# A change to a kernel

A Trainium2 kernel in raw Bass. Each change is traced through the code before it is run; then its result is given, and at the end why.

## The inputs

The reference program's inputs, by name, type and shape:

~~~text
x: int32 [16, 256]
itok_BS_0_15: int32 [16, 256]
itok_BS_0_3: int32 [16, 256]
itok_BS_0_9999: int32 [16, 256]
itok_BS_0_2047: int32 [16, 256]
fside_BS_age_tau: float32 [16, 256]
fside_BS_delays_tau: float32 [16, 256]
L0_tok_word_table: float32 [8000, 192]
L0_tok_modalities_table: float32 [16, 192]
L0_tok_seg_table: float32 [4, 192]
L0_tok_npi_table: float32 [2500, 192]
L0_tok_posi_table: float32 [512, 192]
L0_tok_age_w: float32 [1, 191]
L0_tok_age_b: float32 [191]
L0_tok_age_w0: float32 [1, 1]
L0_tok_age_b0: float32 [1]
L0_tok_delay_w: float32 [1, 191]
L0_tok_delay_b: float32 [191]
L0_tok_delay_w0: float32 [1, 1]
L0_tok_delay_b0: float32 [1]
L0_tok_ln_gamma: float32 [192]
L0_tok_ln_beta: float32 [192]
L0_attn_qkv_w: float32 [576, 192]
L0_attn_qkv_b: float32 [576]
L0_attn_out_w: float32 [192, 192]
L0_attn_out_b: float32 [192]
L0_attn_rel_pos_emb: float32 [33, 16]
L0_ffn_fc1_w: float32 [768, 192]
L0_ffn_fc1_b: float32 [768]
L0_ffn_fc2_w: float32 [192, 768]
L0_ffn_fc2_b: float32 [192]
L0_ffn_gate_pair: float32 [6, 2, 192]
L0_ffn_atom_in_w: float32 [5, 768, 192]
L0_ffn_atom_in_b: float32 [5, 768]
L0_ffn_atom_out_w: float32 [5, 192, 768]
L0_ffn_atom_out_b: float32 [5, 192]
L0_ffn_balance_bias: float32 [6, 2]
~~~

## The kernel

This version passes the check below. Parts that the changes do not touch are left out, as marked.

~~~python
import concourse.bass as bass
# ... lines 2 to 7 stand in the diff
AX = mybir.AxisListType
B, T, D = 16, 256, 192
P = 128
TC = T // P
TILES = B * TC
NH, HD = 12, 16
HG = 4
GRP = NH // HG
ROW = P // HG
REL = 16
NREL = 2 * REL + 1
BLK = 16
NEAR = 3 * BLK
EXT = NEAR + BLK - 1
BPT = P // BLK
KEYS = T + P + 2 * BLK
REL_AT = [BLK + P, BLK]
NEAR_AT = P
HID = 768
HT = HID // P
NTAB = 5
TABLE_ROWS = [8000, 16, 4, 2500, 512]
NCLS, NATOM = 6, 5
SCALE = -HD ** -0.5
EPS_EMB, EPS_LN, EPS_NORM = 1e-12, 1e-5, 1e-12
TURN = 6.283185307179586
TURN_HI = 6.28125
TURN_LO = TURN - TURN_HI
# ... lines 36 to 41 stand in the diff
        self.eng, self.sem, self.n, self.past = eng, sem, 0, 0
    def __call__(self, instruction):
        instruction.then_inc(self.sem, 1)
        self.n += 1
        self.eng.wait_ge(self.sem, self.past + self.n)
    def loop(self, i, steps):
        self.n0, self.steps, self.past = self.n, steps, i * steps
    def done(self, iterations):
        assert self.n - self.n0 == self.steps, (self.n - self.n0, self.steps)
        self.n, self.past = self.n0 + iterations * self.steps, 0
def wait(eng, sem, value):
    if not isinstance(value, int) or value > 0:
        eng.wait_ge(sem, value)
def wait_alone(eng, sem, value, passed):
    if not isinstance(value, int):
        eng.wait_ge(sem, value)
        eng.sem_inc(passed, 1)
    elif value > 0:
        eng.wait_ge(sem, value)
def tower(nc, io):
    with ExitStack() as ctx:
        def sb(name, shape, dt=F32):
            return ctx.enter_context(nc.sbuf_tensor(name, shape, dt))
        def sem(name):
            return ctx.enter_context(nc.semaphore(name))
# ... lines 67 to 71 left out
        ident = sb("ident", [P, P])
        xn = sb("xn", [P, TC, D])
        xT = sb("xT", [P, 2, T])
        ids = sb("ids", [P, NTAB, TILES], I32)
        idf = sb("idf", [P, 2, NTAB, TILES])
# ... lines 77 to 93 stand in the diff
        span = sb("span", [P, 2])
        wq_n = sb("wq_n", [P, 2, D + 1])
        wq = sb("wq", [P, 2, NH * ROW])
        wk = sb("wk", [P, 2, NH, ROW])
        wk_d = sb("wk_d", [P, 2, D])
        wv = sb("wv", [P, 2, D])
        wo = sb("wo", [P, GRP, D])
        rel32 = sb("rel32", [P, NREL])
        relx = sb("relx", [P, EXT])
# ... lines 103 to 114 stand in the diff
        near = sb("near", [P, GRP * TC * KEYS * HG])
        rel = near[:, :].rearrange("p (g c k h) -> p g c k h", g=GRP, c=TC, k=KEYS)
        win = near[:, 0:NATOM * 2 * HID].rearrange("p (a t n) -> p a t n", a=NATOM, t=2)
        ssum = sb("ssum", [P, 2, TC, T])
        smin = sb("smin", [P, 2, TC])
        prob = sb("prob", [P, 2, TC, T])
# ... lines 121 to 131 stand in the diff
        hcls = sb("hcls", [NB, D])
        bout = sb("bout", [P, 2, 2, NCLS])
        gate = sb("gate", [P, 2, NCLS, 2])
# ... lines 135 to 158 stand in the diff
        s = {n: sem(n) for n in (
# ... lines 160 to 169 stand in the diff
        gathered = [sem("gathered_even"), sem("gathered_odd")]
# ... lines 171 to 192 stand in the diff
                main(b, b)
                prepare(b + 1)
            with eng.Fori(1, B // 2 - 1) as i:
# ... lines 196 to 202 left out
        def _(sp):
            def load(dst, name, sm):
                sp.dma_start(dst, io[name]).then_inc(s[sm], 16)
            load(ids[:, :, :], "ids", "ids_in")
            load(tau[:, :, :], "tau", "time_in")
            load(t2v_w[:, :, :], "t2v_w", "time_in")
            load(t2v_b[:, :, :], "t2v_b", "time_in")
            load(gamma[:, :], "gamma", "norm_in")
            load(beta[:, :], "beta", "norm_in")
            for dst, name in ((ident[:, :], "ident"), (g_sel[:, :, :, :], "g_sel"),
                              (g_blk[:, :, :], "g_blk"), (rel_hd[:, :, :], "rel_hd"),
# ... lines 214 to 233 stand in the diff
                    rows = bass.AP(
                        tensor=scratch.tensor,
                        offset=(g * TC * P + a * BLK) * EXT * HG + (BLK - 1) * HG,
                        ap=[[(EXT - 1) * HG, BLK], [P * EXT * HG, TC], [1, NEAR * HG]])
# ... lines 238 to 249 stand in the diff
            h_seq = h[:, :, :].rearrange("p (b c) d -> p b c d", c=TC)
            for n in range(NCLS):
                sp.dma_start(hcls[n * B:(n + 1) * B, :], h_seq[n:n + 1, :, 0, :])\
                    .then_inc(s["cls_in"], 16)
            out = io["out"].rearrange("b (c p) d -> b p c d", p=P)
            with sp.Fori(0, B) as b:
                wait_alone(sp, s["y_ready"], b + 1, s["sp_passed"])
                sp.dma_start(out[bass.ds(b, 1), :, :, :].rearrange("b p c d -> p (b c) d"),
                             h[:, bass.ds(b * TC, TC), :]).then_inc(s["stored"], 16)
            sp.wait_ge(s["stored"], 16 * B)
            sp.wait_ge(s["yc_ready"], 1)
# ... lines 261 to 263 left out
            sp.wait_ge(s["stored"], 16 * (B + NCLS))
        @block.gpsimd
        def _(pool):
            chain = Chain(pool, s["pool_chain"])
            chain(pool.memset(near[:, :], 0.0))
            pool.sem_inc(s["zeroed"], 1)
# ... lines 270 to 275 left out
            pool.sem_inc(s["zeroed"], 1)
            tables = [io["word"], io["modal"], io["seg"], io["npi"], io["posi"]]
            pool.wait_ge(s["idx_ok"], 1)
            with pool.Fori(0, B // 2) as i:
                for r in range(2):
                    b = 2 * i + r
                    wait_alone(pool, s["emb_free"], b + 1, s["pool_passed"])
                    pool.tensor_copy(idx_now[:, r, :, :], idx[:, :, bass.ds(b * TC, TC)])\
                        .then_inc(s["idx_staged"], 1)
                    wait_alone(pool, s["idx_staged"], b + 1, s["pool_passed"])
                    for c in range(TC):
                        for j in range(NTAB):
                            pool.indirect_dma_start(
                                out=emb[:, r, c, j, :], out_offset=None, in_=tables[j],
# ... lines 290 to 313 stand in the diff
            with act.Fori(0, B // 2) as i:
                for r in range(2):
                    b = 2 * i + r
                    act.wait_ge(s["angles"], b + 1)
                    act.activation(emb[:, r, :, NTAB:NTAB + 2, D - 1:D], angle[:, :, :, D - 1:D],
                                   ACT.Copy)
                    act.activation(emb[:, r, :, NTAB:NTAB + 2, 0:D - 1],
                                   angle[:, :, :, 0:D - 1], ACT.Sin).then_inc(s["sines"], 1)
            def root(k):
                act.wait_ge(s["root"], k)
                act.activation(st[:, 1, :], st[:, 0, :], ACT.Sqrt).then_inc(s["root_ready"], 1)
# ... lines 325 to 342 stand in the diff
                        .then_inc(s["xT_ready"], 1)
                if before and k == 0:
# ... lines 345 to 358 stand in the diff
                    act.activation(v_new[:, :, :].rearrange("p c d -> p (c d)"),
                                   psum[:, XB, 0:TC * D], ACT.Copy).then_inc(s["v_ready"], 1)
            def outputs(b, g):
                act.wait_ge(s["o_psum"], b * GRP + g + 1)
                wait(act, s["oT_ready"], b * GRP + g)
                act.activation(o_sb[:, :], psum[:, OB, 0:T], ACT.Copy).then_inc(s["o_ready"], 1)
            phase_b(act, slot)
            root(3)
            act.preload_act_table(ACT.Gelu)
            def transposed(b):
                act.wait_ge(s["xT_psum"], B + b + 1)
                act.activation(xT[:, 0, :], psum[:, 6, 0:T], ACT.Copy)
                act.activation(xT[0:LAST, 1, :], psum[0:LAST, 6, T:2 * T], ACT.Copy)\
                    .then_inc(s["xT_ready"], 1)
            def gelus(b, r):
                for j in range(3):
                    act.wait_ge(s["f_psum"], b * 3 + j + 1)
                    if j == 0:
                        wait(act, s["y_psum"], b - 1)
# ... lines 378 to 380 left out
            for j in range(3):
                act.wait_ge(s["hid_psum"], j + 1)
                act.activation(hidT[:, 2 * j:2 * j + 2, :, :, :]
                               .rearrange("p t r n b -> p (t r n b)"),
                               psum[:, j, 0:4 * NB], ACT.Gelu).then_inc(s["hid_ready"], 1)
# ... lines 386 to 393 left out
        def _(dve):
# ... lines 395 to 409 left out
            body = chain
            with dve.Fori(0, B // 2) as i:
                chain.loop(i, 2 * 6)
                for r in range(2):
# ... lines 414 to 433 left out
                    dve.wait_ge(gathered[r], (i + 1) * 16 * TC * NTAB)
                    rows = h[:, bass.ds(b * TC, TC), :]
# ... lines 436 to 462 left out
            def normalise(dst, b):
                for c in range(TC):
                    tile = bass.ds(b * TC + c, 1)
                    last = dve.tensor_scalar(dst[c], h[:, tile, :], mean[:, tile],
                                             rstd[:, tile], ALU.subtract, ALU.mult)
                return last
            deviations(EPS_EMB, 1)
            dve.wait_ge(s["norm_in"], 32)
            with dve.Fori(0, B) as b:
                chain.loop(b, 3)
                rows = h[:, bass.ds(b * TC, TC), :]
                chain(normalise([h[:, bass.ds(b * TC + c, 1), :] for c in range(TC)], b))
                chain(dve.tensor_tensor(rows, rows, gamma[:, None, :].to_broadcast([P, TC, D]),
                                        ALU.mult))
                chain(dve.tensor_tensor(rows, rows, beta[:, None, :].to_broadcast([P, TC, D]),
                                        ALU.add))
                for c in range(TC):
                    last = dve.bn_stats(bn6[:, bass.ds(b * TC + c, 1), :],
                                        h[:, bass.ds(b * TC + c, 1), :])
                last.then_inc(s["h_ready"], 1)
# ... lines 483 to 489 stand in the diff
                last = dve.tensor_scalar(g_sel[:, t, :, HD:ROW],
                                         g_blk[:, t, :, None].to_broadcast([P, NH, ROW - HD]),
                                         span[:, t:t + 1], None, ALU.mult)
            last.then_inc(s["g_ready"], 1)
            dve.wait_ge(s["zeroed"], 2)
            dve.tensor_copy(wk[:, :, :, 0:HD],
                            wk_d[:, :, :].rearrange("p t (h d) -> p t h d", d=HD))\
                .then_inc(s["wk_ready"], 1)
# ... lines 498 to 501 left out
            chain(dve.tensor_scalar(relx[:, :], relx[:, :], rel32[:, 0:1], None, ALU.subtract))
            for k in range(HG):
                last = dve.tensor_scalar(rel_bd[:, :, k], relx[:, :], hmask[:, k:k + 1], None,
                                         ALU.mult)
            last.then_inc(s["relbd_ready"], 1)
            dve.wait_ge(s["wq_psum"], 1)
            dve.memset(wq[:, 1, :], 0.0)
# ... lines 509 to 515 stand in the diff
                    if hg == 0:
                        dve.wait_ge(rel_in[g], (b + n // NH + 1) * N_RD)
                    wait(dve, s["p_ready"], unit - 1)
                    wait_alone(dve, s["s_psum"], unit + 1, s["dve_passed"])
                    for c in range(TC):
                        last = dve.tensor_tensor_reduce(
                            ssum[:, n % 2, c, :], psum[:, S0 + n % 2, c * T:(c + 1) * T],
# ... lines 523 to 547 stand in the diff
                    for c in range(TC):
# ... lines 549 to 571 stand in the diff
            dve.wait_ge(s["ffn_in"], 48)
            def prepare(b):
                wait(dve, s["xT_psum"], B + b)
                normalise([xn[:, c, :] for c in range(TC)], b).then_inc(s["xn_ready"], 1)
                dve.wait_ge(s["xT_ready"], B + b + 1)
                dve.tensor_copy(clsT[:, 0, :, bass.ds(b, 1)], xT[:, 0, 0:NCLS, None])
                dve.tensor_copy(clsT[0:LAST, 1, :, bass.ds(b, 1)], xT[0:LAST, 1, 0:NCLS, None])\
                    .then_inc(s["sq_ready"], 1)
            def results(b, r):
                rows = h[:, bass.ds(b * TC, TC), :]
                dve.wait_ge(s["cls_in"], 16 * NCLS)
# ... lines 583 to 660 left out
            for t, n in ((0, P), (1, LAST)):
                last = dve.tensor_tensor(
                    ycT[0:n, t, :].rearrange("p (n b) -> p n b", b=B),
                    cand[0:n, t, 0, :, :], cand[0:n, t, 1, :, :], ALU.add)
            last.then_inc(s["cand_ready"], 1)
            dve.wait_ge(s["yc_psum"], 1)
            dve.tensor_tensor(hcls[:, :], psum[0:NB, 6, 0:D], hcls[:, :], ALU.add)\
                .then_inc(s["yc_ready"], 1)
# ... lines 669 to 675 stand in the diff
                    last = mm(psum[0:hi - lo, bank, 0:NH * ROW], wq_n[:, t, lo:hi],
                              g_sel[:, t, :, :].rearrange("p h r -> p (h r)"),
                              start=t == 0, stop=t == 1)
            last.then_inc(s["wq_psum"], 1)
            pe.wait_ge(s["wq_ready"], 1)
# ... lines 681 to 702 stand in the diff
                                psum[:, T0 + k % 2, t * T + c * P:t * T + (c + 1) * P],
                                prob[:, k % 2, c, t * P:(t + 1) * P], ident[:, :])
# ... lines 705 to 718 stand in the diff
                        nc.tensor.transpose(psum[:, XB, c * P:(c + 1) * P], xn[:, c, 0:P],
                                            ident[:, :])
# ... lines 721 to 753 stand in the diff
                    for c in range(TC):
                        last = mm(psum[:, RB, c * EXT * HG:(c + 1) * EXT * HG],
                                  qT[:, g, c * P:(c + 1) * P],
# ... lines 757 to 763 stand in the diff
                            last = mm(psum[:, XB, c * D:(c + 1) * D], xT[:, t, c * P:(c + 1) * P],
# ... lines 765 to 784 stand in the diff
                pe.wait_ge(s["xn_ready"], B + b + 1)
                wait(pe, s["sq_ready"], b)
                for c in range(TC):
                    nc.tensor.transpose(psum[:, 6, c * P:(c + 1) * P], xn[:, c, 0:P], ident[:, :])
                    last = nc.tensor.transpose(psum[0:LAST, 6, T + c * P:T + (c + 1) * P],
                                               xn[:, c, P:D], ident[:, :])
                last.then_inc(s["xT_psum"], 1)
                pe.wait_ge(s["xT_ready"], B + b + 1)
                for j in range(3):
                    wait(pe, s["f_ready"], (b - 2) * 3 + j + 1)
# ... lines 795 to 800 left out
            def second(b, r):
                pe.wait_ge(s["f_ready"], b * 3 + 3)
                wait(pe, s["y_ready"], b)
# ... lines 804 to 822 left out
            pe.wait_ge(s["wout_in"], 16)
# ... lines 824 to 862 left out
def kernel(**inputs):
# ... lines 864 to 868 left out
    at = {k[len("L0_attn_"):]: v for k, v in a.items() if k.startswith("L0_attn_")}
# ... lines 870 to 872 left out
    def rows(v):
# ... lines 874 to 879 left out
    def spread(v):
        full = np.zeros((GRP, HG, ROW) + v.shape[1:], v.dtype)
        full[:, :, :HD] = v.reshape((GRP, HG, HD) + v.shape[1:])
        return full.reshape((GRP, P) + v.shape[1:]).swapaxes(0, 1)
    part, tok = np.arange(P), np.arange(T)
    qkv_w, qkv_b = at["qkv_w"], at["qkv_b"]
    wo = spread(at["out_w"].T).copy()
# ... lines 887 to 900 stand in the diff
        "tau": np.stack([by_tile(a["fside_BS_age_tau"]), by_tile(a["fside_BS_delays_tau"])], 1),
        "t2v_w": rows(np.stack([np.concatenate([t["age_w"][0], t["age_w0"][0]]),
                                np.concatenate([t["delay_w"][0], t["delay_w0"][0]])])),
        "t2v_b": rows(np.stack([np.concatenate([t["age_b"], t["age_b0"]]),
                                np.concatenate([t["delay_b"], t["delay_b0"]])])),
        "gamma": rows(t["ln_gamma"]), "beta": rows(t["ln_beta"]),
        "word": t["word_table"], "modal": t["modalities_table"], "seg": t["seg_table"],
        "npi": t["npi_table"], "posi": t["posi_table"],
        "ident": np.eye(P, dtype=np.float32),
        "g_sel": halves(g_sel), "g_blk": halves(same.astype(np.float32)),
        "rel_hd": halves(np.tile(rel_T, (NH, 1))),
        "wq_n": halves(np.concatenate([qkv_w[0:D], qkv_b[0:D, None]], 1)),
        "wk": halves(qkv_w[D:2 * D].T, qkv_b[None, D:2 * D]),
# ... lines 914 to 920 stand in the diff
        "wout": f["atom_out_w"].transpose(0, 2, 1).reshape(NATOM, HT, P, D).transpose(2, 0, 1, 3),
        "bout": halves(np.stack([f["atom_out_b"][right].T, f["atom_out_b"][left].T], 1)),
        "gate": halves(f["gate_pair"].transpose(2, 0, 1)),
        "bal": rows(f["balance_bias"].T),
        "ones": np.ones((P, P), np.float32),
# ... lines 926 to 934 left out
~~~

## The check

Each version is built for the chip and then run in the instruction-level simulator with its race detector on. The run must end, and the outputs must be finite and agree with the reference within bounds. A version can fail by a data race, a semaphore race, a deadlock, NaN or inf, wrong values, a read of memory that it has not written, or a refusal by the build. The simulator fills memory that was never written with NaN and refuses most reads of bytes that still belong to an earlier tile.

## Change 1, to the kernel above

~~~diff
--- before.py
+++ after.py
@@ -2,6 +2,7 @@
 from concourse import mybir
 from contextlib import ExitStack
 F32 = mybir.dt.float32
+F32R = mybir.dt.float32r
 I32 = mybir.dt.int32
 ALU = mybir.AluOpType
 ACT = mybir.ActivationFunctionType
@@ -36,6 +37,9 @@
 ROUND = 12582912.0
 HALF_TURN = 3.1415925
 BIG = 3.0e38
+STACK = 3 * ROW
+MASK = -(1 << 12)
+DVE_COPIES = 3
 LAST = D - P
 class Chain:
     def __init__(self, eng, sem):
@@ -77,17 +81,18 @@
         idx = sb("idx", [P, NTAB, TILES], I32)
         idx_now = sb("idx_now", [P, 2, NTAB, TC], I32)
         tau = sb("tau", [P, 2, TILES])
-        t2v_w = sb("t2v_w", [P, 2, D])
-        t2v_b = sb("t2v_b", [P, 2, D])
-        gamma = sb("gamma", [P, D])
-        beta = sb("beta", [P, D])
-        early = sb("early", [P, 9 * 2 * 2 * D])
+        with ExitStack() as again:
+            shared = again.enter_context(nc.sbuf_tensor("shared", [P, 2 * 2 * GRP * HG * T], F32))
+        shared_r = sb("shared_r", [P, 2 * 2 * GRP * HG * T], F32R)
         n_emb = 2 * TC * (NTAB + 2) * D
-        emb = early[:, 0:n_emb].rearrange("p (r c j d) -> p r c j d", r=2, c=TC, j=NTAB + 2)
-        angle = early[:, n_emb:n_emb + 2 * TC * D].rearrange("p (c w d) -> p c w d", c=TC, w=2)
-        turns = early[:, n_emb + 2 * TC * D:n_emb + 4 * TC * D]\
+        emb = shared[:, 0:n_emb].rearrange("p (r c j d) -> p r c j d", r=2, c=TC, j=NTAB + 2)
+        angle = shared[:, n_emb:n_emb + 2 * TC * D].rearrange("p (c w d) -> p c w d", c=TC, w=2)
+        turns = shared[:, n_emb + 2 * TC * D:n_emb + 4 * TC * D]\
             .rearrange("p (c w d) -> p c w d", c=TC, w=2)
-        wout = early[:, 0:NATOM * HT * D].rearrange("p (a t d) -> p a t d", a=NATOM, t=HT)
+        at = n_emb + 4 * TC * D
+        t2v_w, t2v_b = (shared[:, at + x * D:at + (x + 2) * D].rearrange("p (w d) -> p w d", w=2)
+                        for x in (0, 2))
+        gamma, beta = (shared[:, at + x * D:at + (x + 1) * D] for x in (4, 5))
         g_sel = sb("g_sel", [P, 2, NH, ROW])
         g_blk = sb("g_blk", [P, 2, NH])
         rel_hd = sb("rel_hd", [P, 2, NREL])
@@ -103,12 +108,15 @@
         rel_bd = sb("rel_bd", [P, EXT, HG])
         hmask = sb("hmask", [P, HG])
         q_mask = sb("q_mask", [P, T])
-        k_ind = sb("k_ind", [P, T])
-        sel_sum = sb("sel_sum", [P, P])
+        k_ind = sb("k_ind", [STACK, T])
         qT = sb("qT", [P, GRP, T])
-        kT = sb("kT", [P, GRP, T])
-        mid = sb("mid", [P, GRP * HG * T])
-        qm = mid[:, :].rearrange("p (g h t) -> p g h t", g=GRP, h=HG)
+        q_hi = sb("q_hi", [P, GRP, T])
+        q_lo = sb("q_lo", [P, GRP, T])
+        k_hi = sb("k_hi", [P, GRP, T])
+        k_lo = sb("k_lo", [P, GRP, T])
+        (sQ, sK), (sQ_r, sK_r) = (
+            [x[0:STACK, :].rearrange("p (r x g h t) -> p r x g h t", r=2, x=2, g=GRP, h=HG)
+             [:, :, side, :, :, :] for side in range(2)] for x in (shared, shared_r))
         v_new = sb("v_new", [P, TC, D])
         v1 = sb("v1", [P, TC, NH, ROW])
         r_sb = sb("r_sb", [P, GRP, TC, EXT * HG])
@@ -121,11 +129,11 @@
         late = sb("late", [P, GRP * HG * 2 * T])
         pT = late[:, :].rearrange("p (g h s t) -> p g h s t", g=GRP, h=HG, s=2)
         gT = late[:, 0:2 * HT * T].rearrange("p (r n t) -> p r n t", r=2, n=HT)
+        rsum = sb("rsum", [P, GRP, TC, HG])
+        rinv = sb("rinv", [P, TC, HG])
+        rinvs = sb("rinvs", [P, TC, HG, ROW])
         o_sb = sb("o_sb", [P, T])
-        o_inv = sb("o_inv", [P, T])
         oT = sb("oT", [P, GRP, T])
-        w1 = sb("w1", [P, 2, HID])
-        w2 = sb("w2", [P, HT, D])
         b2 = sb("b2", [P, D])
         NB = NCLS * B
         clsT = sb("clsT", [P, 2, NCLS, B])
@@ -135,24 +143,27 @@
         bal = sb("bal", [P, 2, NCLS])
         ones = sb("ones", [P, P])
         taken = [0]
-        def from_mid(*shape):
+        def late_part(*shape):
             n = 1
             for x in shape:
                 n *= x
-            part = mid[:, taken[0]:taken[0] + n]
+            part = shared[:, taken[0]:taken[0] + n]
             taken[0] += n
             names = "abcd"[:len(shape)]
             return part.rearrange(f"p ({' '.join(names)}) -> p {' '.join(names)}",
                                   **dict(zip(names, shape)))
-        hidT = from_mid(HT, 2, NCLS, B)
-        sq = from_mid(2, NB + 2 * NCLS)
-        prod = from_mid(2, 2, NCLS, B)
-        nrm = from_mid(3, NB + 2 * NCLS)
-        lg = from_mid(2, NCLS, B)
-        mx = from_mid(NCLS, B)
-        den = from_mid(NCLS, B)
-        first = from_mid(NCLS, B)
-        cand = from_mid(2, 2, NCLS, B)
+        w1 = late_part(2, HID)
+        w2 = late_part(HT, D)
+        wout = late_part(NATOM, HT, D)
+        hidT = late_part(HT, 2, NCLS, B)
+        sq = late_part(2, NB + 2 * NCLS)
+        prod = late_part(2, 2, NCLS, B)
+        nrm = late_part(3, NB + 2 * NCLS)
+        lg = late_part(2, NCLS, B)
+        mx = late_part(NCLS, B)
+        den = late_part(NCLS, B)
+        first = late_part(NCLS, B)
+        cand = late_part(2, 2, NCLS, B)
         ycT = sb("ycT", [P, 2, NB])
         psum = ctx.enter_context(nc.psum_tensor("psum", [P, 8, 512], F32))
         scratch = nc.dram_tensor("rel_terms", [GRP, TC, P, EXT * HG], F32).ap()
@@ -160,10 +171,10 @@
             "ids_in", "time_in", "norm_in", "attn_in", "ffn_in", "gate_in", "wout_in", "win_in",
             "dve_chain", "pool_chain", "dve_passed", "pool_passed", "sp_passed", "idx_ok", "idx_staged", "emb_free", "angles",
             "sines", "h_ready", "deviation", "zeroed",
-            "g_ready", "wq_psum", "wq_ready", "wk_ready", "relbd_ready",
-            "xn_ready", "xT_psum", "xT_ready", "qk_psum", "qk_ready", "qm_ready", "r_psum",
+            "g_ready", "wq_psum", "wq_ready", "wk_ready", "relbd_ready", "ind_ready", "parts_ready", "pT_act", "pT_dve", "inverse",
+            "xn_ready", "xT_psum", "xT_ready", "qk_psum", "qk_ready", "r_psum",
             "r_ready", "v_psum", "v_ready", "v1_ready", "s_psum", "s_min", "p_ready", "pT_psum",
-            "pT_ready", "o_psum", "o_ready", "sum_psum", "oT_ready", "out_psum", "h2_ready",
+            "o_psum", "o_ready", "oT_ready", "out_psum", "h2_ready",
             "f_psum", "f_ready", "y_psum", "y_ready", "stored", "cls_in",
             "sq_ready", "norms_psum", "root", "root_ready", "gates", "exps", "weights",
             "hid_psum", "hid_ready", "cand_psum", "cand_ready", "yc_psum", "yc_ready")}
@@ -171,22 +182,40 @@
         r_stored = [sem(f"r_stored{g}") for g in range(GRP)]
         rel_in = [sem(f"rel_in{g}") for g in range(GRP)]
         N_RD = 16 * BPT
+        q_in = [sem(f"q_in{k}") for k in range(HG)]
+        k_in = [sem(f"k_in{k}") for k in range(HG)]
+        N_ATTN = 12
+        R_SLOTS = (3, 6, 10)
+        QK = {7: 0, 9: 1, 11: 2, 1: 3, 2: 4, 3: 5}
+        QK_OF = [("q", 0), ("q", 1), ("k", 0), ("k", 1), ("q", 2), ("k", 2)]
         block = ctx.enter_context(nc.Block())
         S0, T0, OB, XB, QB, RB = 0, 2, 4, 5, 6, 7
         def phase_b(eng, slot, before_loop=None):
-            def body(b, now, before, ahead):
+            def body(b, r, now, before, ahead, ahead2):
                 for k in range(NH):
-                    slot(b, k, now, before, ahead)
-            body(-1, False, False, True)
-            body(0, True, False, True)
-            with eng.Fori(1, B - 1) as b:
+                    slot(b, r, k, now, before, ahead, ahead2)
+            body(-2, 0, False, False, False, True)
+            body(-1, 1, False, False, True, True)
+            body(0, 0, True, False, True, True)
+            with eng.Fori(0, B // 2 - 2) as i:
                 if before_loop:
-                    before_loop(b - 1)
-                body(b, True, True, True)
+                    before_loop(i)
+                for r in range(2):
+                    body(2 * i + r + 1, 1 - r, True, True, True, True)
             if before_loop:
                 before_loop(None)
-            body(B - 1, True, True, False)
-            body(B, False, True, False)
+            body(B - 3, 1, True, True, True, True)
+            body(B - 2, 0, True, True, True, False)
+            body(B - 1, 1, True, True, False, False)
+            body(B, 0, False, True, False, False)
+        def copied(eng, b, k):
+            if k < 0:
+                b, k = b - 1, k + NH
+            n, m = k // DVE_COPIES, k % DVE_COPIES
+            if m == DVE_COPIES - 1:
+                wait(eng, s["pT_dve"], b * (NH // DVE_COPIES) + n + 1)
+            else:
+                wait(eng, s["pT_act"], b * (NH - NH // DVE_COPIES) + n * (DVE_COPIES - 1) + m + 1)
         def phase_c(prepare, main, eng):
             prepare(0)
             for b in range(2):
@@ -214,20 +243,18 @@
                               (wq_n[:, :, :], "wq_n"), (wk_d[:, :, :], "wk"), (wv[:, :, :], "wv"),
                               (wo[:, :, :], "wo"), (rel32[:, :], "rel32"), (hmask[:, :], "hmask"),
                               (q_mask[:, :], "q_mask"), (k_ind[:, :], "k_ind"),
-                              (sel_sum[:, :], "sel_sum")):
+                              ):
                 load(dst, name, "attn_in")
-            for dst, name in ((w1[:, :, :], "w1"), (w2[:, :, :], "w2"), (b2[:, :], "b2")):
-                load(dst, name, "ffn_in")
+            load(b2[:, :], "b2", "ffn_in")
             for dst, name in ((bout[:, :, :, :], "bout"), (gate[:, :, :, :], "gate"),
                               (bal[:, :, :], "bal"), (ones[:, :], "ones")):
                 load(dst, name, "gate_in")
-            sp.wait_ge(s["h_ready"], B)
-            load(wout[:, :, :, :], "wout", "wout_in")
-            def near_terms(b, g):
+            def store_terms(b, g):
                 wait_alone(sp, s["r_ready"], b * GRP + g + 1, s["sp_passed"])
                 wait_alone(sp, rel_in[g], b * N_RD, s["sp_passed"])
                 sp.dma_start(scratch[g].rearrange("c p e -> p c e"), r_sb[:, g, :, :])\
                     .then_inc(r_stored[g], 16)
+            def windows(b, g):
                 wait_alone(sp, r_stored[g], (b + 1) * 16, s["sp_passed"])
                 wait_alone(sp, s["s_min"], (b - 1) * NH + HG * (g + 1), s["sp_passed"])
                 for a in range(BPT):
@@ -238,12 +265,32 @@
                     at = NEAR_AT + a * BLK
                     sp.dma_start(rel[a * BLK:(a + 1) * BLK, g, :, at:at + NEAR, :], rows)\
                         .then_inc(rel_in[g], 16)
-            wait(sp, s["zeroed"], 1)
-            for g in range(GRP):
-                near_terms(0, g)
-            with sp.Fori(1, B) as b:
-                for g in range(GRP):
-                    near_terms(b, g)
+            def stack_queries(b, r, k):
+                for n, part in enumerate((q_hi, q_hi, q_lo)):
+                    sp.dma_start(sQ[n * ROW:(n + 1) * ROW, r, :, k, :],
+                                 part[k * ROW:(k + 1) * ROW, :, :]).then_inc(q_in[k], 16)
+            def sequence(b, r):
+                store_terms(b, 0)
+                wait_alone(sp, s["parts_ready"], b + 1, s["sp_passed"])
+                wait_alone(sp, s["s_psum"], (b - 1) * NH, s["sp_passed"])
+                for k in range(HG):
+                    if k == 2:
+                        windows(b, 0)
+                    stack_queries(b, r, k)
+                for g in range(1, GRP):
+                    store_terms(b, g)
+                    windows(b, g)
+            sp.wait_ge(s["zeroed"], 1)
+            sp.wait_ge(s["h_ready"], B)
+            for b in range(2):
+                sequence(b, b)
+            with sp.Fori(1, B // 2) as i:
+                for r in range(2):
+                    sequence(2 * i + r, r)
+            sp.wait_ge(s["s_psum"], B * NH)
+            load(w1[:, :, :], "w1", "ffn_in")
+            load(w2[:, :, :], "w2", "ffn_in")
+            load(wout[:, :, :, :], "wout", "wout_in")
             sp.wait_ge(s["s_min"], B * NH)
             load(win[:, :, :, :], "win", "win_in")
             sp.wait_ge(s["h2_ready"], B)
@@ -290,24 +337,27 @@
                                 in_offset=bass.IndirectOffsetOnAxis(
                                     ap=idx_now[:, r, j, c:c + 1], axis=0))\
                                 .then_inc(gathered[r], 16)
-            def one_head_queries(b):
-                for g in range(GRP):
-                    wait_alone(pool, s["qk_ready"], b * GRP + g + 1, s["pool_passed"])
-                    for k in range(HG):
-                        ins = pool.tensor_scalar(qm[:, g, k, :], qT[:, g, :], hmask[:, k:k + 1],
-                                                 None, ALU.mult)
-                    ins.then_inc(s["qm_ready"], 1)
+            def stack_keys(b, r):
+                wait_alone(pool, s["parts_ready"], b + 1, s["pool_passed"])
+                wait_alone(pool, s["s_psum"], (b - 1) * NH, s["pool_passed"])
+                for k in range(HG):
+                    for n, part in enumerate((k_hi, k_lo, k_hi)):
+                        pool.dma_start(sK[n * ROW:n * ROW + HD, r, :, k, :],
+                                       part[k * ROW:k * ROW + HD, :, :]).then_inc(k_in[k], 16)
             def values(b):
                 pool.wait_ge(s["v_ready"], b + 1)
                 wait_alone(pool, s["o_psum"], b * GRP, s["pool_passed"])
                 pool.tensor_copy(v1[:, :, :, 0:HD],
                                  v_new[:, :, :].rearrange("p c (h d) -> p c h d", d=HD))\
                     .then_inc(s["v1_ready"], 1)
-            one_head_queries(0)
-            values(0)
-            with pool.Fori(1, B) as b:
-                one_head_queries(b)
+            pool.wait_ge(s["ind_ready"], 1)
+            for b in range(2):
+                stack_keys(b, b)
                 values(b)
+            with pool.Fori(1, B // 2) as i:
+                for r in range(2):
+                    stack_keys(2 * i + r, r)
+                    values(2 * i + r)
         @block.scalar
         def _(act):
             act.preload_act_table(ACT.Sin)
@@ -325,18 +375,32 @@
             root(1)
             root(2)
             act.preload_act_table(ACT.Exp)
-            def slot(b, k, now, before, ahead):
+            act.wait_ge(s["attn_in"], 16 * N_ATTN)
+            act.wait_ge(s["h_ready"], B)
+            for r in range(2):
+                last = act.activation(
+                    sK[:, r, :, :, :].rearrange("p g h t -> p (g h) t"),
+                    k_ind[:, None, :].to_broadcast([STACK, NH, T]), ACT.Copy)
+            last.then_inc(s["ind_ready"], 1)
+            def slot(b, r, k, now, before, ahead, ahead2):
                 n = k + 2
                 if now if n < NH else ahead:
-                    unit = b * NH + n
+                    unit, g, hg = b * NH + n, (n % NH) // HG, n % HG
                     act.wait_ge(s["s_min"], unit + 1)
                     wait(act, s["pT_psum"], unit - 1)
                     for c in range(TC):
                         ins = act.activation(prob[:, n % 2, c, :], ssum[:, n % 2, c, :], ACT.Exp,
-                                             bias=smin[:, n % 2, c:c + 1], scale=-1.0)
+                                             bias=smin[:, n % 2, c:c + 1], scale=-1.0,
+                                             accum_out=rsum[:, g, c, hg:hg + 1])
                     ins.then_inc(s["p_ready"], 1)
-                if ahead and k == 1:
-                    u = b + 1
+                if now and k % DVE_COPIES < DVE_COPIES - 1:
+                    act.wait_ge(s["pT_psum"], b * NH + k + 1)
+                    wait(act, s["o_psum"], (b - 1) * GRP + k // HG + 1)
+                    act.activation(pT[:, k // HG, k % HG, :, :]
+                                   .rearrange("p s t -> p (s t)"), psum[:, T0 + k % 2, :],
+                                   ACT.Copy).then_inc(s["pT_act"], 1)
+                if ahead2 and k == 6:
+                    u = b + 2
                     act.wait_ge(s["xT_psum"], u + 1)
                     act.activation(xT[:, 0, :], psum[:, XB, 0:T], ACT.Copy)
                     act.activation(xT[0:LAST, 1, :], psum[0:LAST, XB, T:2 * T], ACT.Copy)\
@@ -345,14 +409,14 @@
                     outputs(b - 1, GRP - 1)
                 if now and k in (4, 8):
                     outputs(b, k // 4 - 1)
-                if ahead and k in (3, 7, 11):
-                    u, g = b + 1, k // 4
+                if ahead and k in R_SLOTS:
+                    u, g = b + 1, R_SLOTS.index(k)
                     act.wait_ge(s["r_psum"], u * GRP + g + 1)
                     wait(act, r_stored[g], u * 16)
                     act.activation(r_sb[:, g, :, :].rearrange("p c e -> p (c e)"),
                                    psum[:, RB, 0:TC * EXT * HG], ACT.Copy)\
                         .then_inc(s["r_ready"], 1)
-                if ahead and k == 4:
+                if ahead and k == 5:
                     u = b + 1
                     act.wait_ge(s["v_psum"], u + 1)
                     wait(act, s["v1_ready"], u)
@@ -483,7 +547,7 @@
             chain.done(B)
             dve.wait_ge(s["h_ready"], B)
             deviations(EPS_LN, 2)
-            dve.wait_ge(s["attn_in"], 16 * 13)
+            dve.wait_ge(s["attn_in"], 16 * N_ATTN)
             chain(dve.tensor_tensor(span[:, :], rel_hd[:, :, NREL - 1], rel_hd[:, :, 0],
                                     ALU.subtract))
             for t in range(2):
@@ -509,7 +573,10 @@
             chain(dve.tensor_copy(wq[:, 0, :], psum[:, S0, 0:NH * ROW]))
             dve.tensor_copy(wq[0:LAST + 1, 1, :], psum[0:LAST + 1, T0, 0:NH * ROW])\
                 .then_inc(s["wq_ready"], 1)
-            def slot(b, k, now, before, ahead):
+            def xn_rows(b):
+                wait(dve, s["xT_psum"], b)
+                normalise([xn[:, c, :] for c in range(TC)], b).then_inc(s["xn_ready"], 1)
+            def slot(b, r, k, now, before, ahead, ahead2):
                 n = k + 2
                 if now if n < NH else ahead:
                     unit, g, hg = b * NH + n, (n % NH) // HG, n % HG
@@ -523,25 +590,26 @@
                             rel[:, g, c, REL_AT[c]:REL_AT[c] + T, hg], 1.0, BIG,
                             ALU.add, ALU.min, smin[:, n % 2, c:c + 1])
                     last.then_inc(s["s_min"], 1)
-                if now:
-                    unit = b * NH + k
-                    dve.wait_ge(s["pT_psum"], unit + 1)
-                    if k % HG == 0:
-                        wait(dve, s["o_psum"], (b - 1) * GRP + k // HG + 1)
+                if now and k % DVE_COPIES == DVE_COPIES - 1:
+                    dve.wait_ge(s["pT_psum"], b * NH + k + 1)
+                    wait(dve, s["o_psum"], (b - 1) * GRP + k // HG + 1)
                     dve.tensor_copy(pT[:, k // HG, k % HG, :, :]
                                     .rearrange("p s t -> p (s t)"), psum[:, T0 + k % 2, :])\
-                        .then_inc(s["pT_ready"], 1)
+                        .then_inc(s["pT_dve"], 1)
                 if before and k == 1:
                     outputs(b - 1, GRP - 1)
                 if now and k in (5, 9):
                     outputs(b, k // 4 - 1)
-                if ahead and k == 0:
-                    wait(dve, s["xT_psum"], b + 1)
-                    normalise([xn[:, c, :] for c in range(TC)], b + 1)\
-                        .then_inc(s["xn_ready"], 1)
-                if before and k == 2:
+                if now and k in (3, 7, 11):
+                    g = k // 4
+                    dve.wait_ge(s["p_ready"], b * NH + HG * (g + 1))
+                    chain(dve.reciprocal(rinv[:, :, :], rsum[:, g, :, :]))
+                    wait(dve, s["o_psum"], b * GRP + g)
+                    dve.tensor_copy(rinvs[:, :, :, :],
+                                    rinv[:, :, :, None].to_broadcast([P, TC, HG, ROW]))                        .then_inc(s["inverse"], 1)
+                if before and k == 3:
                     u = b - 1
-                    dve.wait_ge(s["out_psum"], u + 1)
+                    dve.wait_ge(s["out_psum"], TC * (u + 1))
                     rows = h[:, bass.ds(u * TC, TC), :]
                     chain(dve.tensor_tensor(rows, psum[:, RB, 0:TC * D]
                                             .rearrange("p (c d) -> p c d", c=TC), rows, ALU.add))
@@ -549,23 +617,42 @@
                         last = dve.bn_stats(bn6[:, bass.ds(u * TC + c, 1), :],
                                             h[:, bass.ds(u * TC + c, 1), :])
                     last.then_inc(s["h2_ready"], 1)
-                if ahead and k in (2, 6, 10):
-                    u, g = b + 1, k // 4
-                    dve.wait_ge(s["qk_psum"], u * GRP + g + 1)
-                    dve.tensor_tensor(qT[:, g, :], psum[:, QB, 0:T], q_mask[:, :], ALU.mult)
-                    dve.tensor_tensor(kT[:, g, :], psum[:, QB, T:2 * T], k_ind[:, :], ALU.add)\
-                        .then_inc(s["qk_ready"], 1)
+                if k in QK and (ahead2 if QK[k] < 3 else ahead):
+                    u, n = (b + 2 if QK[k] < 3 else b + 1), QK[k]
+                    what, g = QK_OF[n]
+                    dve.wait_ge(s["qk_psum"], u * len(QK) + n + 1)
+                    new = psum[:, QB, n % 2 * T:(n % 2 + 1) * T]
+                    if what == "q":
+                        dve.tensor_tensor(qT[:, g, :], new, q_mask[:, :], ALU.mult)\
+                            .then_inc(s["qk_ready"], 1)
+                    else:
+                        if g == 0:
+                            for hg in range(HG):
+                                wait(dve, k_in[hg], u * 3 * 16)
+                        chain(dve.tensor_scalar(k_hi[:, g, :].bitcast(I32), new.bitcast(I32),
+                                                MASK, None, ALU.bitwise_and))
+                        dve.tensor_tensor(k_lo[:, g, :], new, k_hi[:, g, :], ALU.subtract)\
+                            .then_inc(s["qk_ready"], 1)
+                    if n == len(QK) - 1:
+                        for hg in range(HG):
+                            wait(dve, q_in[hg], u * 3 * 16)
+                        chain(dve.tensor_scalar(q_hi[:, :, :].bitcast(I32),
+                                                qT[:, :, :].bitcast(I32), MASK, None,
+                                                ALU.bitwise_and))
+                        dve.tensor_tensor(q_lo[:, :, :], qT[:, :, :], q_hi[:, :, :],
+                                          ALU.subtract).then_inc(s["parts_ready"], 1)
+                if ahead2 and k == 4:
+                    xn_rows(b + 2)
             def outputs(b, g):
-                dve.wait_ge(s["sum_psum"], b * GRP + g + 1)
-                chain(dve.reciprocal(o_inv[:, :], psum[:, OB, T:2 * T]))
-                wait(dve, s["out_psum"], b)
-                dve.tensor_tensor(oT[:, g, :], o_sb[:, :], o_inv[:, :], ALU.mult)\
+                dve.wait_ge(s["o_ready"], b * GRP + g + 1)
+                wait(dve, s["out_psum"], TC * b)
+                dve.tensor_tensor(oT[:, g, :], o_sb[:, :], psum[:, OB, T:2 * T], ALU.mult)\
                     .then_inc(s["oT_ready"], 1)
             def loops(i):
                 if i is None:
-                    chain.done(B - 2)
+                    chain.done(B // 2 - 2)
                 else:
-                    chain.loop(i, 3 + 1)
+                    chain.loop(i, 2 * (1 + 2 * GRP + 1))
             phase_b(dve, slot, loops)
             dve.wait_ge(s["h2_ready"], B)
             deviations(EPS_LN, 3)
@@ -669,7 +756,7 @@
         @block.tensor
         def _(pe):
             mm = nc.tensor.matmul
-            pe.wait_ge(s["attn_in"], 16 * 13)
+            pe.wait_ge(s["attn_in"], 16 * N_ATTN)
             pe.wait_ge(s["g_ready"], 1)
             for bank, lo, hi in ((S0, 0, P), (T0, P, D + 1)):
                 for t in range(2):
@@ -681,22 +768,23 @@
             pe.wait_ge(s["wk_ready"], 1)
             pe.wait_ge(s["relbd_ready"], 1)
             pe.wait_ge(s["zeroed"], 2)
-            def slot(b, k, now, before, ahead):
+            def slot(b, r, k, now, before, ahead, ahead2):
                 n = k + 2
                 if now if n < NH else ahead:
                     unit, g, hg = b * NH + n, (n % NH) // HG, n % HG
-                    if hg == 0:
-                        pe.wait_ge(s["qm_ready"], (b + n // NH) * GRP + g + 1)
+                    u, ru = (b, r) if n < NH else (b + 1, 1 - r)
+                    if g == 0:
+                        pe.wait_ge(q_in[hg], (u + 1) * 3 * 16)
+                        pe.wait_ge(k_in[hg], (u + 1) * 3 * 16)
                     wait(pe, s["s_min"], unit - 1)
                     for c in range(TC):
                         last = mm(psum[:, S0 + n % 2, c * T:(c + 1) * T],
-                                  qm[:, g, hg, c * P:(c + 1) * P], kT[:, g, :],
-                                  start=True, stop=True)
+                                  sQ_r[:, ru, g, hg, c * P:(c + 1) * P],
+                                  sK_r[:, ru, g, hg, :], start=True, stop=True)
                     last.then_inc(s["s_psum"], 1)
                 if now:
-                    unit = b * NH + k
-                    pe.wait_ge(s["p_ready"], unit + 1)
-                    wait(pe, s["pT_ready"], unit - 1)
+                    pe.wait_ge(s["p_ready"], b * NH + k + 1)
+                    copied(pe, b, k - 2)
                     for t in range(2):
                         for c in range(TC):
                             last = nc.tensor.transpose(
@@ -705,14 +793,8 @@
                     last.then_inc(s["pT_psum"], 1)
                 if before and k == 0:
                     outputs(b - 1, GRP - 1)
-                if before and k == 1:
-                    row_sums(b - 1, GRP - 1)
-                if now and k in (4, 8):
-                    outputs(b, k // 4 - 1)
-                if now and k in (5, 9):
-                    row_sums(b, k // 4 - 1)
-                if ahead and k == 1:
-                    u = b + 1
+                if ahead2 and k == 6:
+                    u = b + 2
                     pe.wait_ge(s["xn_ready"], u + 1)
                     wait(pe, s["v_ready"], u)
                     for c in range(TC):
@@ -721,33 +803,34 @@
                         last = nc.tensor.transpose(psum[0:LAST, XB, T + c * P:T + (c + 1) * P],
                                                    xn[:, c, P:D], ident[:, :])
                     last.then_inc(s["xT_psum"], 1)
-                if ahead and k in (2, 6, 10):
-                    u, g = b + 1, k // 4
-                    if g == 0:
+                if k in QK and (ahead2 if QK[k] < 3 else ahead):
+                    u, n = (b + 2 if QK[k] < 3 else b + 1), QK[k]
+                    what, g = QK_OF[n]
+                    if n == 0:
                         pe.wait_ge(s["xT_ready"], u + 1)
-                    wait(pe, s["qk_ready"], u * GRP + g)
-                    for q, w in ((0, wq), (1, wk[:, :, :, :].rearrange("p t h r -> p t (h r)"))):
-                        for t in range(2):
-                            last = mm(psum[:, QB, q * T:(q + 1) * T],
-                                      w[:, t, g * P:(g + 1) * P], xT[:, t, :],
-                                      start=t == 0, stop=t == 1)
+                    wait(pe, s["qk_ready"], u * len(QK) + n)
+                    w = wq if what == "q" else wk[:, :, :, :].rearrange("p t h r -> p t (h r)")
+                    for t in range(2):
+                        last = mm(psum[:, QB, n % 2 * T:(n % 2 + 1) * T],
+                                  w[:, t, g * P:(g + 1) * P], xT[:, t, :],
+                                  start=t == 0, stop=t == 1)
                     last.then_inc(s["qk_psum"], 1)
-                if before and k == 2:
-                    u = b - 1
-                    pe.wait_ge(s["oT_ready"], (u + 1) * GRP)
-                    if isinstance(b, int):
-                        wait(pe, s["r_ready"], min(b + 1, B) * GRP)
-                    else:
-                        pe.wait_ge(s["r_ready"], (b + 1) * GRP)
-                    for c in range(TC):
-                        for g in range(GRP):
-                            last = mm(psum[:, RB, c * D:(c + 1) * D],
-                                      oT[:, g, c * P:(c + 1) * P], wo[:, g, :],
-                                      start=g == 0, stop=g == GRP - 1)
+                if before and k in (1, 2):
+                    u, c = b - 1, k - 1
+                    if c == 0:
+                        pe.wait_ge(s["oT_ready"], (u + 1) * GRP)
+                        if isinstance(b, int):
+                            wait(pe, s["r_ready"], min(b + 1, B) * GRP)
+                        else:
+                            pe.wait_ge(s["r_ready"], (b + 1) * GRP)
+                    for g in range(GRP):
+                        last = mm(psum[:, RB, c * D:(c + 1) * D],
+                                  oT[:, g, c * P:(c + 1) * P], wo[:, g, :],
+                                  start=g == 0, stop=g == GRP - 1)
                     last.then_inc(s["out_psum"], 1)
-                if ahead and k in (3, 7, 11):
-                    u, g = b + 1, k // 4
-                    pe.wait_ge(s["qk_ready"], u * GRP + g + 1)
+                if ahead and k in R_SLOTS:
+                    u, g = b + 1, R_SLOTS.index(k)
+                    pe.wait_ge(s["qk_ready"], u * len(QK) + QK_OF.index(("q", g)) + 1)
                     wait(pe, s["r_ready"], u * GRP + g)
                     if before and g == 0:
                         pe.wait_ge(s["h2_ready"], b)
@@ -757,7 +840,9 @@
                                   rel_bd[:, :, :].rearrange("p e h -> p (e h)"),
                                   start=True, stop=True)
                     last.then_inc(s["r_psum"], 1)
-                if ahead and k == 4:
+                if now and k in (4, 8):
+                    outputs(b, k // 4 - 1)
+                if ahead and k == 5:
                     u = b + 1
                     for c in range(TC):
                         for t in range(2):
@@ -765,20 +850,22 @@
                                       wv[:, t, :], start=t == 0, stop=t == 1)
                     last.then_inc(s["v_psum"], 1)
             def outputs(b, g):
-                pe.wait_ge(s["pT_ready"], b * NH + HG * (g + 1))
+                for k in (HG - 2, HG - 1):
+                    copied(pe, b, HG * g + k)
                 if g == 0:
                     pe.wait_ge(s["v1_ready"], b + 1)
                 wait(pe, s["oT_ready"], b * GRP + g)
                 for t in range(2):
                     for k in range(HG):
-                        last = mm(psum[k * ROW:(k + 1) * ROW, OB, 0:T],
-                                  v1[:, t, HG * g + k, :], pT[:, g, k, t, :],
-                                  start=t == 0, stop=t == 1, tile_position=(0, k * ROW))
+                        mm(psum[k * ROW:(k + 1) * ROW, OB, 0:T],
+                           v1[:, t, HG * g + k, :], pT[:, g, k, t, :],
+                           start=t == 0, stop=t == 1, tile_position=(0, k * ROW))
+                pe.wait_ge(s["inverse"], b * GRP + g + 1)
+                for c in range(TC):
+                    last = mm(psum[:, OB, T + c * P:T + (c + 1) * P],
+                              rinvs[:, c, :, :].rearrange("p h r -> p (h r)"), ident[:, :],
+                              start=True, stop=True)
                 last.then_inc(s["o_psum"], 1)
-            def row_sums(b, g):
-                pe.wait_ge(s["o_ready"], b * GRP + g + 1)
-                mm(psum[:, OB, T:2 * T], sel_sum[:, :], o_sb[:, :], start=True, stop=True)\
-                    .then_inc(s["sum_psum"], 1)
             phase_b(pe, slot)
             pe.wait_ge(s["ffn_in"], 48)
             def first(b, r):
@@ -887,14 +974,14 @@
     wo[HD, 0] = at["out_b"]
     rel_T = at["rel_pos_emb"].T
     place = (part % ROW - HD)[:, None]
+    high = (part // ROW != 1)[:, None]
     q_mask = ((place < 0) | (place >= tok // BLK + 2)).astype(np.float32)
-    k_ind = (place == tok // BLK).astype(np.float32)
+    k_ind = (high & (place == tok // BLK)).astype(np.float32)[:STACK]
     heads = (part[:, None] // ROW == np.arange(HG)).astype(np.float32)
     hd = np.arange(2 * P)
     same = (hd[:, None] // HD == np.arange(NH)) * np.float32(SCALE)
     g_sel = np.zeros((2 * P, NH, ROW), np.float32)
     g_sel[:, :, :HD] = same[:, :, None] * (hd[:, None, None] % HD == np.arange(HD))
-    sel_sum = (part[:, None] == part // ROW * ROW + HD).astype(np.float32)
     left, right = [0, 0, 1, 1, 2, 2], [3, 4, 3, 4, 3, 4]
     arrays = {
         "ids": np.stack([by_tile(a[n]) for n in INPUTS], 1),
@@ -914,7 +1001,7 @@
         "wv": halves(qkv_w[2 * D:].T, qkv_b[None, 2 * D:]),
         "wo": wo,
         "rel32": spread(np.tile(rel_T, (NH, 1)))[:, 0],
-        "hmask": heads, "q_mask": q_mask, "k_ind": k_ind, "sel_sum": sel_sum,
+        "hmask": heads, "q_mask": q_mask, "k_ind": k_ind,
         "w1": halves(f["fc1_w"].T, f["fc1_b"][None]),
         "w2": f["fc2_w"].T.reshape(HT, P, D).swapaxes(0, 1), "b2": rows(f["fc2_b"]),
         "win": np.stack([halves(w.T, b[None]) for w, b in zip(f["atom_in_w"], f["atom_in_b"])], 1),
~~~

### Trace

1. Hunks in order.
   - Constants: F32R, STACK=96, MASK=-4096, DVE_COPIES=3.
   - SBUF: `shared`/`shared_r` replace `early`, `mid`, `w1`, `w2`, t2v and gamma/beta; `q_hi/q_lo/k_hi/k_lo`, `rsum`, `rinv`, `rinvs` are new; `kT`, `sel_sum`, `o_inv` go.
   - Semaphores: `ind_ready`, `parts_ready`, `pT_act`, `pT_dve`, `inverse`, `q_in`, `k_in` are new; `qm_ready`, `pT_ready`, `sum_psum` go.
   - `phase_b` runs two sequences per trip, with two-ahead work.
   - SP stacks queries and loads w1, w2, wout late; Pool stacks keys.
   - ACT seeds sK, accumulates `rsum`, and copies two of three pT.
   - DVE splits hi/lo, inverts sums, and re-slots its work.
   - PE scores in fp32r from the stacks; its slots for QB (6), RB (7), XB (5), OB (4) move.
   - Host: `k_ind` is cut to 96 rows.

2. Sizes. `shared` is 2·2·3·4·256 = 12288 words. Early use: emb 5376, angle and turns 1536, then 1152, ending at 8064. Late use: 1536+1152+5760+1152+216+384+324+192+96+96+96+384 = 11388. Both fit.
   Growth: 15648 words added, 14976 removed, so 2688 bytes. The printed tensors add to 45978 words (183912 bytes); h at 32·192 words gives 208488. The Trainium skill gives about 208 KiB, 212992 bytes. The statistics lie in left-out lines; `bn6` is about 768 bytes and the others are one or a few [P,TILES] rows, so about 210 KB. It appears to fit, with a thin margin that cannot be closed exactly.

3. Does `shared_r` lie on `shared`? The `again` stack closes before `shared_r` is allocated at the same size, so the freed bytes are taken again. DMAs and ACT write the F32 name and PE reads the F32R name. The skill says a float32r DMA destination counts as a cast; the F32 name avoids that on both SP and Pool.

4. Who writes each operand byte? `stack_queries` writes three 32-row blocks, all 96 rows of sQ. Keys write rows 0-15 of each block; rows 16-31 come from the ACT copy of `k_ind` over all 96 rows, both r. Pool waits `ind_ready` 1 first. ACT waits `attn_in` 192 (12 listed loads) and `h_ready` B, so emb, gamma and beta are finished with; SP also waits `h_ready` B.

5. Arithmetic. Pairings are hi·hi, hi·lo, lo·hi. The indicator is off only in block 1 (`part // ROW != 1`), so bucket terms receive hi+lo once. MASK keeps 11 stored mantissa bits and the remainder is exact. The skill says bit operations are raw on the 32-bit lane, with a raw immediate. lo·lo is near 2^-24 relative and negligible.

6. Loop ranges. Bodies run b=-2,-1,0; trips i=0..5 give 1..12; then 13,14,15,16. r is 1 for odd b and 0 for even. Chain calls per body: three reciprocals, one h add, three k masks, one q mask, 8 in all; two bodies give 16 = `2 * (1 + 2 * GRP + 1)`. `done(6)` agrees.

7. Can k_hi or q_hi be overwritten under a stacking DMA? For u=1: `k_in` >= 48 on all four before k_hi group 0, and `q_in` >= 48 before q_hi. Only then does `parts_ready` become 2, releasing the next DMAs. So increments of sequence u+1 cannot fill a wait for sequence u; the skill's warning about two in-flight DMAs sharing a semaphore is met, since the three of one group are all counted. Sequence 2 reuses r=0 after `s_psum` >= 12, when all of sequence 0's scores are complete.

8. Does q_hi read a stale qT? Group 2 is written at slot 2, n=4. At slot 3 DVE waits the n=5 `qk_psum`, which PE issues only after `qk_ready` >= 6u+5. The write has completed. PE's r matmuls read qT at slots 3, 6, 10 and the rewrites are at 7, 9 and the next 2, each after a later PE matmul's increment; PE matmuls complete in order by the skill.

9. PSUM banks. QB: each PE step waits all earlier `qk_ready`. XB: v of b+1 at slot 5, its ACT copy, then the slot 6 transposes wait `v_ready`; xT's old readers lie earlier on PE. RB: projections at slots 1 and 2 wait `r_ready`; DVE waits `out_psum` 2(u+1); r at slot 3 waits `h2_ready`. The second `start` in RB clears bits only after group c=0 is complete.

10. OB. Value matmuls then the `rinvs` matmuls run under `oT_ready` >= 3b+g; ACT copies after `o_psum`, and DVE reads columns 256-511 only after `o_ready`. ACT and DVE therefore do not meet in bank 4. The product gives rinvs[token, head-row], the layout of o_sb, and the ones column times 1/sum yields 1 for the bias row.

11. pT copies. k%3=2 is DVE. Outputs g=1 wait for heads 6 and 7, both ACT; is head 5 covered? PE's slot 7 transposes waited `copied(b,5)`. Head 8 is covered at slot 10, head 2 directly, head 11 directly. For b=1, k=0, `copied(1,-2)` is (0,10): n=3, m=1, `pT_act` >= 8. Correct.

12. `rsum` and `rinvs`. Group 0 is inverted at slot 3 after `p_ready` 12b+4; ACT rewrites it only after the s_min of slot 10, later on DVE past a chained wait. `rinvs` waits `o_psum` 3b+g, so PE has read the previous copy.

13. A deadlock? At body -1 slot 3: r group 0, n=5 and `parts_ready` 1 occur; SP stores, stacks heads 0 and 1, brings window 0, then stacks 2 and 3. PE's slot 10 needs `q_in[0]`/`k_in[0]` 48, DVE's needs `rel_in[0]` 128; SP has issued the DMAs for `q_in[0]` and `rel_in[0]` before needing r group 2, which PE gives at slot 10, and Pool issues those for `k_in[0]` after `parts_ready` 1. Middle: PE slot 1 needs oT of b-1, from ACT slot 0 and DVE slot 1, neither behind PE slot 1's projection. PE slot 3 r waits the h add, which precedes DVE's n=5. Pool's values(b) needs `o_psum` 3b from PE slot 0 of b, before its keys b+1 are wanted at slot 10. Body 16 makes only the last output, projection and h add, with its bn_stats. No cycle.

14. Tail. w1, w2 and wout load after `s_psum` 192, when no score reads the stacks; `ffn_in` still totals 48 with b2. The tail's readers keep these semaphores in the printed lines.

15. No fault was found. The riskiest access is PE's fp32r read of the double-buffered stacks, closed by `q_in`/`k_in` >= 48(u+1) together with the DVE waits before `parts_ready`. What remains open is the thin space margin and the builder's acceptance of the fp32r alias. A pass is forecast.

Verdict before the run: it passes the check (chance of passing: 77 in 100).

### Result

The version read memory that it had not written, or went out of bounds.

~~~text
RuntimeError: Attempt to read data for sbuf tensor shared_r (id: 20) accessed memory that's potentially conflicting with
  - shared (line 85, 
~~~

## Trying a fix

The message refuses a read made through shared_r because its bytes may conflict with shared, allocated at line 85; the rest of the message is cut. The change allocates shared inside the stack `again`, closes it, then allocates shared_r over the freed bytes. The stacking DMAs and ACT's k_ind copy write sQ and sK, which are views of shared. PE's score matmuls read sQ_r and sK_r, views of shared_r, so they read bytes that belong to another allocation. No wait cures that: the order is right but the owner differs. A repair has to give writers and reader one tensor while PE still sees F32R. One allocation with a bitcast view does this; it keeps F32 at the DMAs, whereas an F32R destination would be a cast. No other printed tensor is allocated on freed bytes.

~~~diff
--- before.py
+++ after.py
@@ -82,7 +82,6 @@
         idx_now = sb("idx_now", [P, 2, NTAB, TC], I32)
         tau = sb("tau", [P, 2, TILES])
-        with ExitStack() as again:
-            shared = again.enter_context(nc.sbuf_tensor("shared", [P, 2 * 2 * GRP * HG * T], F32))
-        shared_r = sb("shared_r", [P, 2 * 2 * GRP * HG * T], F32R)
+        shared = sb("shared", [P, 2 * 2 * GRP * HG * T])
+        shared_r = shared[:, :].bitcast(F32R)
         n_emb = 2 * TC * (NTAB + 2) * D
         emb = shared[:, 0:n_emb].rearrange("p (r c j d) -> p r c j d", r=2, c=TC, j=NTAB + 2)
~~~

Every access to the 12288 words now names one live allocation, so the ownership conflict goes. The space total is unchanged, and bitcast keeps the four-byte element size, so slicing and rearrange give the same shapes. The main risk is the build: with the alias gone, it may object to F32R matmul operands whose bytes are written as F32. The race detector also judges the writers against PE's reads, where the waits on q_in, k_in and s_psum should hold. Chance of passing: 66 in 100.

The patched version was refused by the build.

~~~text
DOES NOT COMPILE: [INTERNAL_ERROR] [NCC_INLA001] Unhandled exception with message: === BIR verification failed ===
Reason: Instruction output is consumed by FP32r matmult I-3117 but is not rounded to FP32r
Instruction: I-54
Opcode: DMACopy
Instruction Source: (DMACopy: I-54)Source Kernel "kernel:"File "kernel.py",line 233
Output index: 0
Argument AP:
Access Pattern: [[12288,128],[1,384]]
Offset: 6912
Memory Location: {shared}@SB<0,49632>(128x49152)#Internal DebugInfo: <shared||[128, 12288]>
~~~

### A second try, on top of the first

The first fault is out of sight, but the first patch fell short: by one name it brought F32 writers onto the FP32r matmul's tensor. The message names I-54, a DMA into shared at offset 6912, 384 words; 5376 + 1536 = 6912, so it loads t2v_w. The build likely wants every writer of that tensor rounded to FP32r, and ACT's k_ind copy would fail likewise. The two allocations must return, since early and late data stay F32, but the stacks are to be written under shared_r as F32R. The simulator let emb be read through shared, so its owner is likely the last writer's tensor. The Trainium skill's DMA page ties casts to GpSimd, so the query stacking moves from SP to Pool beside the keys, under the same waits on parts_ready and s_psum.

~~~diff
--- before.py
+++ after.py
@@ -82,6 +82,7 @@
         idx_now = sb("idx_now", [P, 2, NTAB, TC], I32)
         tau = sb("tau", [P, 2, TILES])
-        shared = sb("shared", [P, 2 * 2 * GRP * HG * T])
-        shared_r = shared[:, :].bitcast(F32R)
+        with ExitStack() as again:
+            shared = again.enter_context(nc.sbuf_tensor("shared", [P, 2 * 2 * GRP * HG * T], F32))
+        shared_r = sb("shared_r", [P, 2 * 2 * GRP * HG * T], F32R)
         n_emb = 2 * TC * (NTAB + 2) * D
         emb = shared[:, 0:n_emb].rearrange("p (r c j d) -> p r c j d", r=2, c=TC, j=NTAB + 2)
@@ -265,17 +266,6 @@
                     sp.dma_start(rel[a * BLK:(a + 1) * BLK, g, :, at:at + NEAR, :], rows)\
                         .then_inc(rel_in[g], 16)
-            def stack_queries(b, r, k):
-                for n, part in enumerate((q_hi, q_hi, q_lo)):
-                    sp.dma_start(sQ[n * ROW:(n + 1) * ROW, r, :, k, :],
-                                 part[k * ROW:(k + 1) * ROW, :, :]).then_inc(q_in[k], 16)
             def sequence(b, r):
-                store_terms(b, 0)
-                wait_alone(sp, s["parts_ready"], b + 1, s["sp_passed"])
-                wait_alone(sp, s["s_psum"], (b - 1) * NH, s["sp_passed"])
-                for k in range(HG):
-                    if k == 2:
-                        windows(b, 0)
-                    stack_queries(b, r, k)
-                for g in range(1, GRP):
+                for g in range(GRP):
                     store_terms(b, g)
                     windows(b, g)
@@ -341,6 +331,9 @@
                 wait_alone(pool, s["s_psum"], (b - 1) * NH, s["pool_passed"])
                 for k in range(HG):
+                    for n, part in enumerate((q_hi, q_hi, q_lo)):
+                        pool.dma_start(sQ_r[n * ROW:(n + 1) * ROW, r, :, k, :],
+                                       part[k * ROW:(k + 1) * ROW, :, :]).then_inc(q_in[k], 16)
                     for n, part in enumerate((k_hi, k_lo, k_hi)):
-                        pool.dma_start(sK[n * ROW:n * ROW + HD, r, :, k, :],
+                        pool.dma_start(sK_r[n * ROW:n * ROW + HD, r, :, k, :],
                                        part[k * ROW:k * ROW + HD, :, :]).then_inc(k_in[k], 16)
             def values(b):
@@ -379,5 +372,5 @@
             for r in range(2):
                 last = act.activation(
-                    sK[:, r, :, :, :].rearrange("p g h t -> p (g h) t"),
+                    sK_r[:, r, :, :, :].rearrange("p g h t -> p (g h) t"),
                     k_ind[:, None, :].to_broadcast([STACK, NH, T]), ACT.Copy)
             last.then_inc(s["ind_ready"], 1)
~~~

All writers of shared_r now give F32R, and the matmul reads what was written under its own name. The q_in and k_in totals stay 48 per sequence and head, and the space total is unchanged. Each masked part has at most 12 significant bits, so the cast should keep it. The risks are the build's view of a casting DMA as rounded, and the simulator's rule for two names on the same bytes, inferred from one message. Chance of passing: 62 in 100.

The patched version passed the check.

The run confirms writing and reading the stacks under `shared_r` as F32R; it was not run on a chip. The patch cures the fault but gives up SP's share of the stacking; `sQ` and `sK` remain unused. "The two allocations must return" is unproven, as is "every writer of that tensor": the build named one DMA. That `emb` was read through `shared` rests on left-out DVE lines. That the owner is the last writer's tensor is not in the message, which is cut; it is an inference that the pass agrees with. No run tested the ACT hunk alone.

## Why change 1 failed

The deciding rule is the check's: most reads of bytes that still belong to another tensor are refused, PE's score reads here among them, and nothing in the failing version writes through `shared_r`. Before the change, scores read `qm` and `kT`, F32 tensors read and written under one name each. The first try exposed a second rule, the build's: as the message puts it for the DMA of t2v_w into the matmul's tensor `shared`, an output that counts as consumed by an FP32r matmul has to be rounded to FP32r. Against ownership only the checker objects: a chip sees the same addresses, and `q_in`, `k_in` and `ind_ready` order the writes before the reads. How a chip multiplies F32 bytes read as F32R was not run.

The trace in hindsight. Step 3 went wrong. It noted "DMAs and ACT write the F32 name and PE reads the F32R name" and treated this only as a way round the DMA cast rule, so identical bytes were taken to suffice. The patched version does the reverse and takes the cast on Pool.

Step 4 asked "Who writes each operand byte?" and answered for `sQ` and `sK`, although the matmul operands are `sQ_r` and `sK_r`. A search for a writer of `shared_r` would have found none.

Step 15 named the right access, but closed it with `q_in` and `k_in`, which order writes and do not change ownership. It left open "the builder's acceptance of the fp32r alias", yet the failing version came to a read; the build refused only the single name of the first try. No step asked whether the F32R operands are written as F32R, which would have led to the rule behind that refusal.

The recounts in step 2 hold: 8064 early words and 11388 late words within 12288.

To carry over. When a change lays a second tensor over freed bytes to read them under another dtype, look for a write through the second name before its first read, and for the dtype of that write. Semaphores that order the bytes do not satisfy a checker that tracks which tensor owns them, and one shared name does not satisfy a build that wants FP32r operands written as FP32r.
